# A change to a kernel

A Trainium2 kernel in Tile for eight cores. Each change is traced through the code before it is run; then its result is given, and at the end why.

## The reference

~~~python
import numpy as np
import jax
import jax.numpy as jnp
def _softmax(x, axis=-1):
    return jax.nn.softmax(x, axis=axis)
def _gelu(x):
    return jax.nn.gelu(x, approximate=True)
def _silu(x):
    return jax.nn.silu(x)
def _sigmoid(x):
    return jax.nn.sigmoid(x)
def _layernorm(x, axis=-1, eps=1e-05):
    m = jnp.mean(x, axis=axis, keepdims=True)
    v = jnp.var(x, axis=axis, keepdims=True)
    return (x - m) / jnp.sqrt(v + eps)
def _scatter_add(tgt, idx, src, axis=0):
    return tgt.at[idx].add(src)
def _segment_sum(src, seg, n):
    return jax.ops.segment_sum(src, seg, n)
kernel_name = 'mk_adj_resnorm_d1_adj_r2_d3861d'
def setup_float32(seed: int=0):
    np.random.seed(seed)
    _w = jnp.asarray
    def _rec_inputs():
        import jax
        import jax.numpy as jnp
        _gk = jax.random.key(0)
        x = 7.22e-05 + 1 * jax.random.normal(jax.random.fold_in(_gk, 1), (32, 256, 128), jnp.float32)
        _w = (1.0 + jnp.arange(256, dtype=jnp.float32)) ** (-0.5)
        _w = _w / _w.mean()
        _pij = jnp.clip(0.015625 * _w[:, None] * _w[None, :], 0.0, 1.0)
        _a = jax.random.uniform(jax.random.fold_in(_gk, 2), (32, 256, 256)) < _pij
        _a = jnp.logical_or(_a, jnp.swapaxes(_a, -1, -2))
        _a = jnp.logical_or(_a, jnp.eye(256, dtype=bool))
        _af = _a.astype(jnp.float32)
        adj = _af
        return (x, adj)
    x, adj = _rec_inputs()
    def _L0_gnn_setup():
        import jax, jax.numpy as jnp
        import numpy as np
        from jax import lax
        DIM = 128
        EPS = 1e-05
        def _bn(h, g, b, m, v):
            scale = g / jnp.sqrt(v + EPS)
            return h * scale[None, :, None] + (b - m * scale)[None, :, None]
        def _conv1d(h, w, pad):
            return lax.conv_general_dilated(h, w, window_strides=(1,), padding=[(pad, pad)], dimension_numbers=('NCH', 'OIH', 'NCH'))
        key = jax.random.key(0)
        ks = jax.random.split(key, 16)
        bs, n, d = (16, 1024, DIM)
        s = 0.05
        return {'x': jax.random.normal(ks[0], (bs, n, d), jnp.float32), 'mask': jnp.ones((bs, n, n), jnp.float32), 'w_se': jax.random.normal(ks[1], (3, d), jnp.float32) * s, 'b_se': jnp.zeros((3,), jnp.float32), 'conv1_w': jax.random.normal(ks[2], (d, d, 1), jnp.float32) * s, 'bn1_g': jnp.ones((d,), jnp.float32), 'bn1_b': jnp.zeros((d,), jnp.float32), 'bn1_m': jnp.zeros((d,), jnp.float32), 'bn1_v': jnp.ones((d,), jnp.float32), 'conv2_w': jax.random.normal(ks[3], (d, d, 17), jnp.float32) * s, 'bn2_g': jnp.ones((d,), jnp.float32), 'bn2_b': jnp.zeros((d,), jnp.float32), 'bn2_m': jnp.zeros((d,), jnp.float32), 'bn2_v': jnp.ones((d,), jnp.float32), 'w_msg': jax.random.normal(ks[4], (d, d), jnp.float32) * s, 'b_msg': jnp.zeros((d,), jnp.float32), 'w_ih': jax.random.normal(ks[5], (3 * d, 2 * d), jnp.float32) * s, 'b_ih': jnp.zeros((3 * d,), jnp.float32), 'w_hh': jax.random.normal(ks[6], (3 * d, d), jnp.float32) * s, 'b_hh': jnp.zeros((3 * d,), jnp.float32)}
    _L0_gnn_all = _L0_gnn_setup()
    _L0_gnn_in = {k: v for k, v in _L0_gnn_all.items() if k in ('w_se', 'b_se', 'conv1_w', 'bn1_g', 'bn1_b', 'bn1_m', 'bn1_v', 'conv2_w', 'bn2_g', 'bn2_b', 'bn2_m', 'bn2_v', 'w_msg', 'b_msg', 'w_ih', 'b_ih', 'w_hh', 'b_hh')}
    del _L0_gnn_all
    return {'x': x, 'adj': adj, 'L0_gnn_w_se': _L0_gnn_in['w_se'], 'L0_gnn_b_se': _L0_gnn_in['b_se'], 'L0_gnn_conv1_w': _L0_gnn_in['conv1_w'], 'L0_gnn_bn1_g': _L0_gnn_in['bn1_g'], 'L0_gnn_bn1_b': _L0_gnn_in['bn1_b'], 'L0_gnn_bn1_m': _L0_gnn_in['bn1_m'], 'L0_gnn_bn1_v': _L0_gnn_in['bn1_v'], 'L0_gnn_conv2_w': _L0_gnn_in['conv2_w'], 'L0_gnn_bn2_g': _L0_gnn_in['bn2_g'], 'L0_gnn_bn2_b': _L0_gnn_in['bn2_b'], 'L0_gnn_bn2_m': _L0_gnn_in['bn2_m'], 'L0_gnn_bn2_v': _L0_gnn_in['bn2_v'], 'L0_gnn_w_msg': _L0_gnn_in['w_msg'], 'L0_gnn_b_msg': _L0_gnn_in['b_msg'], 'L0_gnn_w_ih': _L0_gnn_in['w_ih'], 'L0_gnn_b_ih': _L0_gnn_in['b_ih'], 'L0_gnn_w_hh': _L0_gnn_in['w_hh'], 'L0_gnn_b_hh': _L0_gnn_in['b_hh']}
def reference_float32(x, adj, L0_gnn_w_se, L0_gnn_b_se, L0_gnn_conv1_w, L0_gnn_bn1_g, L0_gnn_bn1_b, L0_gnn_bn1_m, L0_gnn_bn1_v, L0_gnn_conv2_w, L0_gnn_bn2_g, L0_gnn_bn2_b, L0_gnn_bn2_m, L0_gnn_bn2_v, L0_gnn_w_msg, L0_gnn_b_msg, L0_gnn_w_ih, L0_gnn_b_ih, L0_gnn_w_hh, L0_gnn_b_hh):
    import jax
    import jax.numpy as jnp
    def _L0_gnn_ref(x, mask, w_se, b_se, conv1_w, bn1_g, bn1_b, bn1_m, bn1_v, conv2_w, bn2_g, bn2_b, bn2_m, bn2_v, w_msg, b_msg, w_ih, b_ih, w_hh, b_hh):
        import jax, jax.numpy as jnp
        import numpy as np
        from jax import lax
        DIM = 128
        EPS = 1e-05
        def _bn(h, g, b, m, v):
            scale = g / jnp.sqrt(v + EPS)
            return h * scale[None, :, None] + (b - m * scale)[None, :, None]
        def _conv1d(h, w, pad):
            return lax.conv_general_dilated(h, w, window_strides=(1,), padding=[(pad, pad)], dimension_numbers=('NCH', 'OIH', 'NCH'))
        d = x.shape[-1]
        xc = jnp.transpose(x, (0, 2, 1))
        h = _bn(_conv1d(xc, conv1_w, 0), bn1_g, bn1_b, bn1_m, bn1_v)
        h = jax.nn.relu(h)
        h = _bn(_conv1d(h, conv2_w, 8), bn2_g, bn2_b, bn2_m, bn2_v)
        x_conv = jnp.transpose(jax.nn.relu(h + xc), (0, 2, 1))
        s = x @ w_se.T + b_se
        sq = jnp.sum(s * s, axis=-1)
        dist = sq[:, :, None] + sq[:, None, :] - 2.0 * jnp.einsum('bnd,bmd->bnm', s, s)
        A = jnp.exp(-dist) * mask
        msg = jax.nn.relu(x @ w_msg.T + b_msg)
        x_nmp = jnp.einsum('bnm,bmd->bnd', A, msg)
        x_in = jnp.concatenate([x_conv, x_nmp], axis=-1)
        gi = x_in @ w_ih.T + b_ih
        gh = x @ w_hh.T + b_hh
        gi_r, gi_z, gi_n = (gi[..., :d], gi[..., d:2 * d], gi[..., 2 * d:])
        gh_r, gh_z, gh_n = (gh[..., :d], gh[..., d:2 * d], gh[..., 2 * d:])
        r = jax.nn.sigmoid(gi_r + gh_r)
        z = jax.nn.sigmoid(gi_z + gh_z)
        nn_ = jnp.tanh(gi_n + r * gh_n)
        return (1.0 - z) * nn_ + z * x
    x = _layernorm(x + _L0_gnn_ref(x, adj, L0_gnn_w_se, L0_gnn_b_se, L0_gnn_conv1_w, L0_gnn_bn1_g, L0_gnn_bn1_b, L0_gnn_bn1_m, L0_gnn_bn1_v, L0_gnn_conv2_w, L0_gnn_bn2_g, L0_gnn_bn2_b, L0_gnn_bn2_m, L0_gnn_bn2_v, L0_gnn_w_msg, L0_gnn_b_msg, L0_gnn_w_ih, L0_gnn_b_ih, L0_gnn_w_hh, L0_gnn_b_hh), axis=-1)
    return x
_drawn_inputs = setup_float32
def setup_float32(seed=0):
    import zlib
    import numpy as np
    out = dict(_drawn_inputs(seed))
    spreads = {'L0_gnn_b_se': (0.0, 2.0),
     'L0_gnn_bn1_g': (1.0, 0.6),
     'L0_gnn_bn1_b': (0.0, 0.462),
     'L0_gnn_bn1_m': (0.0, 0.418),
     'L0_gnn_bn1_v': (1.0, 0.6),
     'L0_gnn_bn2_g': (1.0, 0.6),
     'L0_gnn_bn2_b': (0.0, 0.7),
     'L0_gnn_bn2_m': (0.0, 0.644),
     'L0_gnn_bn2_v': (1.0, 0.6),
     'L0_gnn_b_msg': (0.0, 0.278),
     'L0_gnn_b_ih': (0.0, 0.295),
     'L0_gnn_b_hh': (0.0, 0.371)}
    factors = {}
    for name, (base, spread) in spreads.items():
        noise = np.random.default_rng([zlib.crc32(name.encode()), seed]).standard_normal(out[name].shape)
        drawn = base * np.exp(spread * noise) if base else spread * noise
        out[name] = jnp.asarray(drawn.astype(out[name].dtype))
    for name, factor in factors.items():
        out[name] = (out[name] * factor).astype(out[name].dtype)
    return out
def setup_inputs():
    return {k: jnp.asarray(v).astype(jnp.bfloat16) for k, v in setup_float32(0).items()}
def reference(**inputs):
    out = reference_float32(**{k: v.astype(jnp.float32) for k, v in inputs.items()})
    return jax.tree.map(lambda v: v.astype(jnp.bfloat16), out)
~~~

## The kernel

This version passes the check below.

~~~python
import concourse.bass as bass
import concourse.tile as tile
from concourse import mybir
from concourse.libnrt import PhysicalAddress, get_dma_mask_from_physical, logical_to_physical_core_id
from concourse.masks import make_identity
ACT = mybir.ActivationFunctionType
ALU = mybir.AluOpType
AX = mybir.AxisListType
BF = mybir.dt.bfloat16
F32 = mybir.dt.float32
I32 = mybir.dt.int32
NB, N, D, TAPS = 4, 256, 128, 17
T = NB * N
EPS = 1e-5
def input_shard_spec():
    eight = ("core_a", "core_b", "hbm")
    return {"x": (eight, None, None), "adj": (eight, None, None)}
def kernel(tc, ins, outs):
    nc = tc.nc
    I = {k.replace("L0_gnn_", ""): v for k, v in ins.items()}
    out = outs[0]
    ET = mybir.EngineType
    with (
        tc.sbuf_pool(name="sb", bufs=1) as P,
        tc.tile_pool(name="ps", bufs=1, space=bass.MemoryType.PSUM) as PS,
        nc.allow_non_contiguous_dma("bias columns"),
    ):
        y = P.tile([128, NB, 2, D], BF, name="y")
        gather = [P.tile([128, 8, 2 * D], BF, name=f"gather{b}") for b in range(NB)]
        with tc.manual_schedule(engines={ET.PE, ET.Activation, ET.DVE, ET.Pool, ET.SP}):
            nc.vector.memset(gather[3][:], 0.0)
            compute(tc, nc, I, P, PS, y, gather, out)
def compute(tc, nc, I, P, PS, y, gather, out):
    V = nc.vector
    col = lambda a: a.rearrange("(g p) -> p g", p=128)
    cb = P.tile([128, 16], BF, name="cb")
    xT = P.tile([128, T], BF, name="xT")
    nc.sync.dma_start_transpose(xT[:], I["x"].rearrange("b n d -> (b n) d"))
    wse3 = P.tile([128, 3], BF, name="wse3")
    nc.scalar.dma_start(out=wse3[:], in_=I["w_se"].rearrange("c d -> d c"))
    w2 = P.tile([128, D, TAPS], BF, name="w2")
    nc.scalar.dma_start(out=w2[:, 0:64, :], in_=I["conv2_w"][:, 0:64, :])
    nc.scalar.dma_start(out=cb[:, 6:7], in_=col(I["bn1_b"]))
    nc.scalar.dma_start(out=w2[:, 64:128, :], in_=I["conv2_w"][:, 64:128, :])
    ri = P.tile([128, 1], I32, name="ri")
    nc.gpsimd.iota(ri[:], [[0, 1]], base=0, channel_multiplier=1)
    nc.gpsimd.dma_start(out=cb[:, 0:1], in_=col(I["bn1_v"]))
    nc.gpsimd.dma_start(out=cb[:, 2:3], in_=col(I["bn1_g"]))
    nc.gpsimd.dma_start(out=cb[:, 4:5], in_=col(I["bn1_m"]))
    ident = P.tile([128, 128], BF, name="ident")
    make_identity(nc, ident[:])
    nc.gpsimd.dma_start(out=cb[:, 1:2], in_=col(I["bn2_v"]))
    w1T = P.tile([128, D], BF, name="w1T")
    nc.sync.dma_start_transpose(w1T[:], I["conv1_w"].rearrange("o i k -> o (i k)"))
    nc.sync.dma_start(out=cb[:, 5:6], in_=col(I["bn2_m"]))
    nc.sync.dma_start(out=cb[:, 7:8], in_=col(I["bn2_b"]))
    nc.sync.dma_start(out=cb[:, 3:4], in_=col(I["bn2_g"]))
    bmsg = P.tile([128, D], BF, name="bmsg")
    nc.sync.dma_start(out=bmsg[:], in_=I["b_msg"].rearrange("(r d) -> r d", r=1).broadcast_to([128, D]))
    wmT = P.tile([128, D], BF, name="wmT")
    nc.sync.dma_start_transpose(wmT[:], I["w_msg"][:, :])
    adjT = P.tile([128, 2, NB * N], BF, name="adjT")
    nc.sync.dma_start_transpose(adjT[:], I["adj"].rearrange("b n m -> (b n) m"))
    wa = P.tile([1, 1], F32, name="wa")
    nc.scalar.activation(wa[:], ident[0:1, 0:1], ACT.Exp)
    whT = P.tile([128, 3 * D], BF, name="whT")
    nc.sync.dma_start_transpose(whT[:], I["w_hh"][:, :])
    wiT = P.tile([128, 2, 3 * D], BF, name="wiT")
    nc.sync.dma_start_transpose(wiT[:], I["w_ih"][:, :])
    nc.sync.dma_start(out=cb[:, 8:11], in_=col(I["b_ih"]))
    nc.sync.dma_start(out=cb[:, 11:14], in_=col(I["b_hh"]))
    warm = P.tile([128, 512], BF, name="warm")
    V.memset(warm[:], -1.0)
    ones = P.tile([128, 128], BF, name="ones")
    nc.gpsimd.memset(ones[:], 1.0)
    mhalf = P.tile([128, 2], F32, name="mhalf")
    nc.gpsimd.memset(mhalf[:], -0.5)
    leps = P.tile([128, 1], F32, name="leps")
    nc.gpsimd.memset(leps[:], (EPS / D) ** 0.5)
    eps = P.tile([128, 1], F32, name="eps")
    nc.gpsimd.memset(eps[:], EPS)
    wp = PS.tile([128, 512], F32, name="wp", tag="c", bufs=2)
    def spin(n, cols=512):
        for _ in range(n):
            nc.tensor.matmul(wp[:, 0:cols], warm[:, 0:128], warm[:, 0:cols], start=True, stop=True)
    spin(6)
    rm = P.tile([128, 1], I32, name="rm")
    V.tensor_single_scalar(rm[:], ri[:], 31, op=ALU.bitwise_and)
    rf = P.tile([128, 1], F32, name="rf")
    V.tensor_copy(rf[:], rm[:])
    K = P.tile([128, 16], F32, name="K")
    kc = lambda i: K[:, i : i + 1]
    isS, g2, g5, g8, g11, neg, loN, cN, t1, cM, oneM, isS2 = [kc(i) for i in range(12)]
    V.tensor_single_scalar(isS, rf[:], 2.5, op=ALU.is_lt)
    V.tensor_single_scalar(g2, rf[:], 2.5, op=ALU.is_gt)
    V.tensor_single_scalar(g5, rf[:], 5.5, op=ALU.is_gt)
    V.tensor_single_scalar(g8, rf[:], 8.5, op=ALU.is_gt)
    V.tensor_single_scalar(g11, rf[:], 11.5, op=ALU.is_gt)
    V.tensor_scalar(neg, isS, 1.0, None, op0=ALU.subtract)
    V.tensor_sub(loN, g5, g8)
    V.tensor_sub(oneM, g2, g8)
    V.tensor_scalar(isS2, isS, 2.0, None, op0=ALU.mult)
    V.scalar_tensor_tensor(t1, g5, -1.0, loN, op0=ALU.mult, op1=ALU.subtract)
    V.tensor_scalar(cN, t1, 1.0, None, op0=ALU.add)
    V.scalar_tensor_tensor(t1, g11, -2.0, g8, op0=ALU.mult, op1=ALU.add)
    V.tensor_add(cM, t1, isS2)
    b1 = P.tile([128, 1], F32, name="b1")
    wS = P.tile([128, 11, 3], BF, name="wS")
    V.tensor_copy(wS[:], wse3[:].unsqueeze(1).broadcast_to([128, 11, 3]))
    wSf = wS[:].rearrange("p a c -> p (a c)")
    sp = PS.tile([128, N], F32, name="sp", tag="g", bufs=4)
    for b in range(NB):
        nc.tensor.matmul(sp[32 * b : 32 * b + 32, :], wSf[:, 0:32], xT[:, b * N : (b + 1) * N], start=True, stop=True)
    ve = P.tile([128, 2], F32, name="ve")
    rs = P.tile([128, 2], F32, name="rs")
    sc = P.tile([128, 2], F32, name="sc")
    bb = P.tile([128, 2], F32, name="bb")
    def bn_scale(i):
        k = slice(i, i + 1)
        nc.gpsimd.tensor_scalar(ve[:, k], cb[:, k], EPS, None, op0=ALU.add)
        nc.gpsimd.tensor_tensor(rs[:, k], ve[:, k], mhalf[:, k], op=ALU.pow)
        nc.gpsimd.tensor_mul(sc[:, k], cb[:, 2 + i : 3 + i], rs[:, k])
    bn_scale(0)
    nc.gpsimd.tensor_mul(b1[:], cb[:, 4:5], sc[:, 0:1])
    nc.gpsimd.tensor_sub(b1[:], cb[:, 6:7], b1[:])
    cen = P.tile([128, 128], BF, name="cen")
    V.tensor_scalar(cen[:], ident[:], -1.0 / D, None, op0=ALU.add)
    cen2 = P.tile([128, 128], BF, name="cen2")
    V.tensor_scalar(cen2[:], cen[:], 2.0, None, op0=ALU.mult)
    cenm = P.tile([128, 128], BF, name="cenm")
    V.tensor_scalar(cenm[:], cen[:], -1.0, None, op0=ALU.mult)
    h = P.tile([128, NB, 2, N // 2], BF, name="h")
    hp = []
    for i in range(2):
        p = PS.tile([128, 512], F32, name="p1", tag="g", bufs=4)
        nc.tensor.matmul(p[:], w1T[:], xT[:, i * 512 : (i + 1) * 512], start=True, stop=True)
        hp.append(p)
    def conv1_out(i):
        nc.scalar.activation(h[:, 2 * i : 2 * i + 2].rearrange("p b c j -> p b j c"), hp[i][:].rearrange("p (b j c) -> p b j c", b=2, c=2), ACT.Relu, bias=b1[:], scale=sc[:, 0:1])
    conv1_out(0)
    sb = P.tile([128, N], BF, name="sbf")
    V.tensor_copy(sb[:], sp[:])
    u = P.tile([128, N], BF, name="u")
    V.tensor_scalar(u[:], sb[:], neg, isS, op0=ALU.mult, op1=ALU.add)
    pq = P.tile([128, N], F32, name="pq")
    V.tensor_mul(pq[:], u[:], sb[:])
    fh = P.tile([128, N], BF, name="fh")
    tn = P.tile([128, N], F32, name="tn")
    tm = P.tile([128, N], F32, name="tm")
    V.tensor_copy(fh[:], pq[:])
    nc.gpsimd.tensor_scalar(tn[:], pq[:], loN, g8, op0=ALU.mult, op1=ALU.add)
    nc.gpsimd.tensor_scalar(tm[:], pq[:], g11, oneM, op0=ALU.mult, op1=ALU.add)
    bn_scale(1)
    nc.gpsimd.tensor_mul(bb[:, 1:2], cb[:, 5:6], sc[:, 1:2])
    nc.gpsimd.tensor_sub(bb[:, 1:2], cb[:, 7:8], bb[:, 1:2])
    gb = P.tile([128, 4], F32, name="gb")
    def gate_bias():
        nc.gpsimd.tensor_add(gb[:, 0:2], cb[:, 8:10], cb[:, 11:13])
        nc.gpsimd.tensor_scalar(gb[:, 1:2], gb[:, 1:2], -1.0, None, op0=ALU.mult)
        nc.gpsimd.tensor_copy(gb[:, 2:3], cb[:, 10:11])
        nc.gpsimd.tensor_copy(gb[:, 3:4], cb[:, 13:14])
    fn = P.tile([128, N], BF, name="fn")
    fm = P.tile([128, N], BF, name="fm")
    spin(1)
    w2T = P.tile([128, TAPS, D], BF, name="w2T")
    wP = P.tile([128, 9, D], BF, name="wP")
    wQ = P.tile([128, 9, D], BF, name="wQ")
    hs = P.tile([128, NB, N // 2], BF, name="hs")
    taps = list(range(0, TAPS, 2)) + list(range(1, TAPS, 2))
    for g, (k0, kn) in enumerate(((0, 3), (3, 3), (6, 3), (9, 4), (13, 4))):
        p = PS.tile([128, 4, D], BF, name="pw", **(dict(tag="t", bufs=2) if g < 2 else dict(tag="g", bufs=4)))
        for k in range(k0, k0 + kn):
            nc.tensor.transpose(p[:, k - k0, :], w2[:, :, taps[k]], ident[:])
        if g == 0:
            V.tensor_copy(w2T[:, k0 : k0 + kn, :], p[:, 0:kn, :])
            V.tensor_add(hs[:, 0:2], h[:, 0:2, 0, :], h[:, 0:2, 1, :])
        elif g == 2:
            V.tensor_copy(w2T[:, k0 : k0 + kn, :], p[:, 0:kn, :])
        else:
            nc.scalar.copy(w2T[:, k0 : k0 + kn, :], p[:, 0:kn, :])
    conv1_out(1)
    V.scalar_tensor_tensor(fn[:], fh[:], cN, tn[:], op0=ALU.mult, op1=ALU.add)
    V.scalar_tensor_tensor(fm[:], fh[:], cM, tm[:], op0=ALU.mult, op1=ALU.add)
    V.tensor_sub(wP[:, 0:4, :], w2T[:, 9:13, :], w2T[:, 0:4, :])
    V.tensor_sub(wP[:, 4:8, :], w2T[:, 13:17, :], w2T[:, 4:8, :])
    V.tensor_scalar(wP[:, 8, :], w2T[:, 8, :], -1.0, None, op0=ALU.mult)
    V.tensor_sub(wQ[:, 1:9, :], w2T[:, 9:17, :], w2T[:, 1:9, :])
    V.tensor_scalar(wQ[:, 0, :], w2T[:, 0, :], -1.0, None, op0=ALU.mult)
    xc = P.tile([128, T], BF, name="xc")
    conv_p = {}
    H = N // 2
    def conv2(b0, nb, part, between=None, at=1):
        bs = slice(b0, b0 + nb)
        if part == "T":
            conv_p[b0] = [PS.tile([128, nb, H], F32, name="pT", tag="c", bufs=2)]
        elif b0 == 3 or part == "P":
            pc = PS.tile([128, 2 if b0 < 3 else 1, nb, H], F32, name="p" + part, tag="c", bufs=2)
            conv_p[b0] += [pc[:, 0]] if b0 == 3 else [pc[:, 0], pc[:, 1], pc]
        if part == "T":
            dst, w, src = conv_p[b0][0][:], w2T, hs[:, bs, :]
        else:
            c = "PQ".index(part)
            dst, w, src = conv_p[b0][1 + c], (wP, wQ)[c], h[:, bs, 1 - c, :]
        for m in range(-4, 5):
            if m == at and between:
                between()
            lo, hi = max(0, -m), min(H, H - m)
            nc.tensor.matmul(dst[:, :, lo:hi], w[:, m + 4, :], src[:, :, lo + m : hi + m], start=(m == -4 and (b0 == 3 or part != "Q")), stop=(m == 4), skip_group_check=True)
    tx = {}
    def conv_t(b0, nb):
        t = P.tile([128, nb, H], F32, name="tsb", bufs=2)
        nc.scalar.activation(t[:], conv_p[b0][0][:], ACT.Identity, bias=bb[:, 1:2], scale=sc[:, 1:2])
        tx[b0] = P.tile([128, 2, nb, H], F32, name="tx", bufs=2)
        xv = xT[:, b0 * N : (b0 + nb) * N].rearrange("p (b j c) -> p c b j", b=nb, c=2)
        nc.gpsimd.tensor_add(tx[b0][:], xv, t[:].unsqueeze(1).broadcast_to([128, 2, nb, H]))
    def conv_out(b0, nb):
        xo = xc[:, b0 * N : (b0 + nb) * N].rearrange("p (b j c) -> p c b j", b=nb, c=2)
        a = P.tile([128, 2, nb, H], F32 if nb == 2 else BF, name=f"ca{nb}", bufs=2)
        V.scalar_tensor_tensor(a[:], conv_p[b0][3][:], sc[:, 1:2], tx[b0][:], op0=ALU.mult, op1=ALU.add)
        if nb == 2:
            nc.scalar.activation(xo, a[:], ACT.Relu)
        else:
            V.tensor_relu(xo, a[:])
    half = {}
    def conv_half(b, c):
        a = half[b, c] = P.tile([128, H], BF, name="cah", bufs=2)
        V.scalar_tensor_tensor(a[:], conv_p[b][1 + c][:, 0, :], sc[:, 1:2], tx[b][:, c, 0, :], op0=ALU.mult, op1=ALU.add)
    def half_out(b, c):
        V.tensor_relu(xc[:, b * N + c : (b + 1) * N : 2], half[b, c][:])
    msg = P.tile([128, 8, D], BF, name="msg")
    pm = []
    def messages():
        for i in range(2):
            p = PS.tile([128, 4, D], F32, name="pm", tag="t", bufs=2)
            for c in range(4):
                k = 4 * i + c
                nc.tensor.matmul(p[:, c, :], xT[:, k * 128 : (k + 1) * 128], wmT[:], start=(c == 0), stop=False, skip_group_check=True)
            pm.append(p)
    def msg_bias(i):
        row = slice(64 * i, 64 * i + 1)
        nc.tensor.matmul(pm[i][:], ones[row, :], bmsg[row, :].unsqueeze(1).broadcast_to([1, 4, D]), start=False, stop=True, skip_group_check=True)
        if i == 0:
            nc.scalar.activation(msg[:, 0:4, :], pm[0][:], ACT.Relu)
        else:
            V.tensor_relu(msg[:, 4:8, :], pm[1][:])
    xn = P.tile([128, T], BF, name="xn")
    am = P.tile([128, NB, 2, N], BF, name="am")
    def dist():
        ps = []
        for b in range(NB):
            p = PS.tile([128, 2, N], F32, name="pd", tag="g", bufs=4)
            ps.append(p)
        msg_bias(0)
        msg_bias(1)
        for mc in range(2):
            for b in range(NB):
                nc.tensor.matmul(
                    ps[b][:, mc, :],
                    fm[32 * b : 32 * b + 15, mc * 128 : (mc + 1) * 128],
                    fn[32 * b : 32 * b + 15, :],
                    start=True, stop=True,
                )
        for b in range(NB):
            e = P.tile([128, 2, N], BF, name="e", bufs=4)
            nc.scalar.activation(e[:], ps[b][:], ACT.Exp)
            V.tensor_mul(am[:, b], e[:], adjT[:, :, b * N : (b + 1) * N])
    def nmp(h):
        q = PS.tile([128, 2, N], F32, name="pn", tag="t", bufs=2)
        for i in range(2):
            b = 2 * h + i
            for mc in range(2):
                nc.tensor.matmul(q[:, i, :], msg[:, 2 * b + mc, :], am[:, b, mc, :], start=(i == 0 and mc == 0), stop=(mc == 1), skip_group_check=True)
        V.tensor_copy(xn[:, h * 512 : (h + 1) * 512], q[:].rearrange("p a n -> p (a n)"))
    G = lambda g: slice(g * D, (g + 1) * D)
    def mm(p, w, r, start, stop):
        nc.tensor.matmul(p, w, r, start=start, stop=stop, skip_group_check=True)
    class Piece:
        def __init__(self, b, c=None):
            self.b, self.c, self.g = b, c, None
            self.n = N if c is None else N // 2
            self.ts = slice(b * N, (b + 1) * N) if c is None else slice(b * N + c, (b + 1) * N, 2)
    def x_r(o):
        o.A = PS.tile([128, 2, o.n], F32, name="pA", tag="g", bufs=4)
        o.B = PS.tile([128, 2, o.n], F32, name="pB", tag="g", bufs=4)
        mm(o.A[:, 0, :], whT[:, G(0)], xT[:, o.ts], True, False)
        mm(o.A[:, 1, :], whT[:, G(2)], xT[:, o.ts], False, True)
    def x_z(o):
        mm(o.B[:, 1, :], whT[:, G(1)], xT[:, o.ts], True, False)
    def n_r(o):
        mm(o.A[:, 0, :], wiT[:, 1, G(0)], xn[:, o.ts], False, False)
    def n_z(o):
        mm(o.B[:, 1, :], wiT[:, 1, G(1)], xn[:, o.ts], False, False)
    def n_n(o):
        mm(o.B[:, 0, :], wiT[:, 1, G(2)], xn[:, o.ts], False, False)
    def post_r(o):
        mm(o.A[:, 0, :], wiT[:, 0, G(0)], xc[:, o.ts], False, True)
    def post_z(o):
        mm(o.B[:, 1, :], wiT[:, 0, G(1)], xc[:, o.ts], False, True)
    def post_n(o):
        mm(o.B[:, 0, :], wiT[:, 0, G(2)], xc[:, o.ts], False, True)
    def gru_x(o):
        x_r(o)
        x_z(o)
    def gru_n(o):
        n_r(o)
        n_n(o)
        n_z(o)
    def gru_post(o):
        post_r(o)
        post_z(o)
        post_n(o)
    def gate_r(o):
        o.r = P.tile([128, o.n], BF, name="r", bufs=2)
        nc.scalar.activation(o.r[:], o.A[:, 0, :], ACT.Sigmoid, bias=gb[:, 0:1])
    def gate_z(o):
        o.z = P.tile([128, o.n], BF, name="omz", bufs=2)
        nc.scalar.activation(o.z[:], o.B[:, 1, :], ACT.Sigmoid, bias=gb[:, 1:2], scale=-1.0)
    def gate(o):
        gate_r(o)
        gate_z(o)
    def rest(o, pe=False):
        o.v = P.tile([128, o.n], BF if pe else F32, name="vb" if pe else "v", bufs=2)
        V.scalar_tensor_tensor(o.v[:], o.A[:, 1, :], gb[:, 3:4], o.r[:], op0=ALU.add, op1=ALU.mult)
        if not pe:
            V.tensor_add(o.v[:], o.B[:, 0, :], o.v[:])
            o.pre = o.v[:]
    def rest_pe(o):
        mm(o.B[:, 0, :], ident[:], o.v[:], False, True)
        o.pre = o.B[:, 0, :]
    def cand(o):
        o.m = P.tile([128, o.n], BF, name="n", bufs=2)
        nc.scalar.activation(o.m[:], o.pre, ACT.Tanh, bias=gb[:, 2:3])
    def early(o):
        o.w = P.tile([128, o.n], BF, name="w", bufs=2)
        V.tensor_mul(o.w[:], o.z[:], xT[:, o.ts])
    def late(o):
        o.t = P.tile([128, o.n], BF, name="tt", bufs=2)
        V.tensor_mul(o.t[:], o.z[:], o.m[:])
    def blend(o):
        bd(o)
        bt(o)
    def bd(o):
        o.d = P.tile([128, o.n], BF, name="d", bufs=2)
        V.tensor_sub(o.d[:], o.m[:], xT[:, o.ts])
    def bt(o):
        o.t = P.tile([128, o.n], BF, name="tt", bufs=2)
        V.tensor_mul(o.t[:], o.z[:], o.d[:])
    def ln_x(o):
        if o.b == 3:
            o.qs = [PS.tile([128, D], F32, name="py", tag="c", bufs=2)[:] for i in range(2)]
        else:
            o.q = PS.tile([128, 2, D], F32, name="py", tag="t", bufs=2)
            o.qs = [o.q[:, i, :] for i in range(2)]
        for i in range(2):
            nc.tensor.matmul(o.qs[i], xT[:, o.b * N + i : (o.b + 1) * N : 2], cen2[:], start=(o.b == 3 or i == 0), stop=False, skip_group_check=True)
    x2 = P.tile([128, 2 * N], BF, name="x2")
    def total(o):
        o.s = P.tile([128, o.n], BF, name="s", bufs=2)
        V.tensor_add(o.s[:], x2[:, o.ts], o.t[:])
    def ln_s(o):
        o.q = PS.tile([128, 2, D], F32, name="py", tag="t", bufs=2)
        for i in range(2):
            nc.tensor.matmul(o.q[:, i, :], o.s[:, i::2], cen[:], start=(i == 0), stop=True, skip_group_check=True)
    def ln_w(o):
        for i in range(2):
            nc.tensor.matmul(o.qs[i], o.w[:, i::2], cenm[:], start=False, stop=False, skip_group_check=True)
    def ln_t(o):
        for i in range(2):
            nc.tensor.matmul(o.qs[i], o.t[:, i::2], cen[:], start=False, stop=True, skip_group_check=True)
    def ln_sq(o, i):
        if i == 0:
            o.ss = P.tile([128, 2], F32, name="ss", bufs=2)
        j = P.tile([128, D], BF, name="junk", bufs=2)
        nc.scalar.activation(j[:], o.q[:, i, :], ACT.Square, bias=leps[:], scale=D**-0.5, accum_out=o.ss[:, i : i + 1])
    def ln_pow(o, i=slice(0, 2)):
        if o.g is None:
            o.g = P.tile([128, 2], F32, name="gl", bufs=2)
        nc.gpsimd.tensor_tensor(o.g[:, i], o.ss[:, i], mhalf[:, i], op=ALU.pow)
    def ln_var(o):
        o.st = P.tile([128, 2, 6], F32, name="st")
        o.mv = P.tile([128, 2, 2], F32, name="mv")
        for i in range(2):
            V.bn_stats(o.st[:, i, :], o.qs[i])
        for i in range(2):
            V.bn_aggr(o.mv[:, i, :], o.st[:, i, :])
        o.g = P.tile([128, 2], F32, name="sd")
        nc.scalar.activation(o.g[:], o.mv[:, :, 1], ACT.Sqrt, bias=eps[:])
    def ln_root(o):
        V.reciprocal(o.g[:], o.g[:])
        V.tensor_scalar(y[:, o.b, 0, :], o.qs[0], o.g[:, 0:1], None, op0=ALU.mult)
        nc.scalar.activation(y[:, o.b, 1, :], o.qs[1], ACT.Copy, scale=o.g[:, 1:2])
    def ln_stat(o):
        for i in range(2):
            ln_sq(o, i)
        ln_pow(o)
    def ln_out(o):
        V.tensor_mul(y[:, o.b], o.q[:], o.g[:].unsqueeze(2).broadcast_to([128, 2, D]))
    conv2(0, 2, "T")
    conv_t(0, 2)
    messages()
    dist()
    conv2(0, 2, "P")
    nc.gpsimd.tensor_add(hs[:, 2:4], h[:, 2:4, 0, :], h[:, 2:4, 1, :])
    conv2(0, 2, "Q")
    gate_bias()
    nc.gpsimd.tensor_scalar(x2[:], xT[:, 0 : 2 * N], 2.0, None, op0=ALU.mult)
    nc.scalar.activation(wa[:], warm[0:1, 0:1], ACT.Sigmoid)
    conv_out(0, 2)
    nmp(0)
    nmp(1)
    with tc.collective(replica_groups=[list(range(8))], shared_outs=[g[:] for g in gather], sems=NB + 1) as cc:
        out_v = out.rearrange("(r b) (p c) d -> b p r (c d)", r=8, c=2)
        def arms(*engines):
            for arm in tc.SwitchCoreId(engines):
                rank = arm.logical % 8
                phys = lambda r: logical_to_physical_core_id(arm.logical - rank + r, arm.node_id_4, trn_type="TRN2")
                masks = [get_dma_mask_from_physical(phys(r), phys(0)) for r in range(1, 8)]
                yield rank, PhysicalAddress.from_phys(phys(0), node_id=arm.node_id_4), masks
        def push(b):
            for rank, root, masks in arms(mybir.EngineType.Pool):
                if rank:
                    mask = masks[rank - 1]
                    cc.remote_dma(gather[b][:, rank, :] if not(b==3 and False) else gather[b][:, rank, 0:128], y[:, b].rearrange("p c d -> p (c d)") if not (b==3 and False) else y[:, b].rearrange("p c d -> p (c d)")[:,0:128], remote_sem=cc.sems[b], pid=root.pnc, routing_id=root.rid, dma_engine_mask=mask, local_sem=cc.sems[NB])
                    if b == NB - 1:
                        cc.wait_inc(cc.sems[NB], NB * bin(mask).count("1"), acquire_for_writing=[y[:]], block_collective=True)
                elif b == 0:
                    cc.wait_entry_barrier(synchronizes=[g[:] for g in gather])
        def own(b):
            for rank, root, masks in arms(mybir.EngineType.SP):
                if not rank:
                    nc.sync.dma_start(out=out_v[b, :, 0], in_=y[:, b].rearrange("p c d -> p (c d)"))
        def store(b):
            for rank, root, masks in arms(mybir.EngineType.Pool, mybir.EngineType.SP):
                if not rank:
                    cc.wait_inc(cc.sems[b], sum(bin(m).count("1") for m in masks), acquire=[gather[b][:]])
                    nc.sync.dma_start(out=out_v[b, :, 1:8], in_=gather[b][:, 1:8, :])
        o0, o1, o2, o3 = (Piece(b) for b in range(NB))
        gru_x(o0)
        gru_x(o1)
        gru_n(o0)
        gru_post(o0)
        gru_n(o1)
        gru_post(o1)
        gate(o0)
        rest(o0)
        gate(o1)
        rest(o1)
        conv2(2, 1, "T")
        conv_t(2, 1)
        conv2(2, 1, "P")
        conv2(2, 1, "Q")
        cand(o0)
        cand(o1)
        gru_x(o2)
        conv2(3, 1, "T")
        conv_t(3, 1)
        blend(o0)
        conv_out(2, 1)
        bd(o1)
        total(o0)
        bt(o1)
        gru_n(o2)
        post_r(o2)
        post_z(o2)
        gate(o2)
        total(o1)
        rest(o2, True)
        conv2(3, 1, "P", lambda: ln_s(o0))
        ln_stat(o0)
        conv2(3, 1, "Q", lambda: ln_s(o1), -2)
        post_n(o2)
        rest_pe(o2)
        ln_stat(o1)
        cand(o2)
        conv_half(3, 0)
        early(o2)
        conv_half(3, 1)
        half_out(3, 0)
        half_out(3, 1)
        x_r(o3)
        n_r(o3)
        x_z(o3)
        n_z(o3)
        ln_out(o0)
        own(0)
        push(0)
        late(o2)
        post_r(o3)
        gate_r(o3)
        n_n(o3)
        post_n(o3)
        post_z(o3)
        gate_z(o3)
        ln_x(o2)
        ln_w(o2)
        ln_t(o2)
        rest(o3, True)
        rest_pe(o3)
        ln_sq(o2, 0)
        ln_pow(o2, slice(0, 1))
        ln_sq(o2, 1)
        cand(o3)
        ln_out(o1)
        own(1)
        push(1)
        ln_pow(o2, slice(1, 2))
        store(0)
        nc.scalar.activation(wa[:], eps[0:1, :], ACT.Sqrt)
        early(o3)
        late(o3)
        ln_x(o3)
        ln_w(o3)
        ln_t(o3)
        ln_out(o2)
        push(2)
        own(2)
        store(1)
        ln_var(o3)
        ln_root(o3)
        push(3)
        store(2)
        own(3)
        store(3)
~~~

## The check

Each version is built for the chip and then run in the instruction-level simulator with its race detector on. The run must end, and the outputs must be finite and agree with the reference within bounds. A version can fail by a data race, a semaphore race, a deadlock, NaN or inf, wrong values, a read of memory that it has not written, or a refusal by the build. The simulator fills memory that was never written with NaN and refuses most reads of bytes that still belong to an earlier tile. Tile gives a tile its slot at its first write; tiles of one tag take their slots in the order in which the code first writes them, while other ready work may be reordered; a deadlock over slots is found when the kernel is built.

## Change 1, to the kernel above

~~~diff
--- before.py
+++ after.py
@@ -519,5 +519,4 @@
         ln_root(o3)
         push(3)
         store(2)
-        own(3)
         store(3)
~~~

### Trace

1. One hunk. The call `own(3)` between `store(2)` and `store(3)` is deleted. It touches: one DMA on the SP queue, issued only on the rank 0 arm, from `y[:, 3]` (SBUF, 128 partitions by 256 bf16) to `out_v[3, :, 0]` in DRAM. No semaphore of `cc.sems`, PSUM bank, pool tag or shape changes. The function `own` itself stays.

2. What did the deleted call write? `own(b)` runs `nc.sync.dma_start(out=out_v[b, :, 0], in_=y[:, b].rearrange("p c d -> p (c d)"))` under `if not rank`. With `out_v = out.rearrange("(r b) (p c) d -> b p r (c d)", r=8, c=2)`, the output has 32 batches, r = 8, b = 4. Index `[3, :, 0]` is r = 0, b = 3, so batch 0*4 + 3 = 3, all 256 rows (128 p by 2 c), 128 columns: 32768 elements.

3. Does another line write batch 3? Run `store` by hand. `store(0)` writes `out_v[0, :, 1:8]`: batches 4, 8, ..., 28. `store(1)` writes batches 5, 9, ..., 29. `store(2)` writes 6, 10, ..., 30. `store(3)` writes `out_v[3, :, 1:8]`: batches 7, 11, ..., 31. The slice starts at r = 1 each time, so r = 0 is never covered by `store`.

4. The remaining `own` calls: `own(0)` writes batch 0, `own(1)` batch 1, `own(2)` batch 2. Together with step 3 that gives 3 + 28 = 31 batches out of 32. Batch 3 has no writer.

5. Could `push(3)` deliver it another way? `push` has `if rank:` around `cc.remote_dma(gather[b][:, rank, :] ...)`, with ranks 1 to 7 sending to the root. On rank 0 it only reaches `elif b == 0: cc.wait_entry_barrier(...)`, which for b = 3 is not taken. So rank 0 sends nothing for b = 3, and its `y[:, 3]` is left in SBUF. Slot 0 of `gather[3]` is filled by `nc.vector.memset(gather[3][:], 0.0)` but is not stored either, since `store(3)` reads `gather[b][:, 1:8, :]`.

6. Is the output written elsewhere? `out` is passed to `compute`, and its only use there is `out_v`. On ranks other than 0 neither `own` nor `store` issues a DMA. The result is therefore gathered at rank 0 alone, and no other core fills batch 3.

7. Does the removal disturb waits? `own` contains no `wait_inc` and increments none of `cc.sems`. `store(3)` still waits on `cc.sems[3]` for the sum of the mask bits of the seven senders, and each sender's `push(3)` is untouched. The local wait `cc.wait_inc(cc.sems[NB], NB * bin(mask).count("1"), acquire_for_writing=[y[:]], block_collective=True)` counts four pushes, still four. The SP wait for `y[:, 3]` from `ln_root(o3)` goes with the deleted DMA; no later line on SP relied on it, because `store(3)` reads `gather[3]`. No deadlock or semaphore race follows.

8. Does a race appear? One reader of `y` is gone and nothing is added. `y[:, 3]` on rank 0 is written by the `V.tensor_scalar` and `nc.scalar.activation` of `ln_root` and then unread there. On other ranks `push(3)` reads it as before. No new pair of accesses arises.

9. What does the check meet in batch 3? No instruction reads those DRAM bytes on the chip, so a refused read inside the kernel does not arise from this. The output bytes of batch 3 were never written. The simulator fills memory never written with NaN, and the check asks that outputs be finite. If the output buffer happened to be zeroed beforehand, the values would instead be finite and wrong against a normalised row of unit variance; the stated fill is NaN, which puts the non-finite result first. The build has no printed check for an incompletely written output, and none is assumed.

10. Weighing: the missing 32768 elements at batch 3 are certain on every schedule, since no line covers r = 0, b = 3. Synchronisation is intact, so the run should reach its end, and the failure should appear when the output is inspected: NaN in batch 3, with wrong finite values as the less likely form.

Verdict before the run: it produces NaN or inf (chance of passing: 2 in 100).

### Result

The version gave wrong values.

~~~text
AssertionError: relative error 1.767995e-01 > 2e-2
assert 0.17679948088750902 < 0.02
~~~

## Why change 1 failed

Another version passed the same check. Against the failing version (the hunks that bear on the fault; 3 others are left out):

~~~diff
--- before.py
+++ after.py
@@ -420,20 +419,25 @@
             for rank, root, masks in arms(mybir.EngineType.Pool):
                 if rank:
                     mask = masks[rank - 1]
-                    cc.remote_dma(gather[b][:, rank, :] if not(b==3 and False) else gather[b][:, rank, 0:128], y[:, b].rearrange("p c d -> p (c d)") if not (b==3 and False) else y[:, b].rearrange("p c d -> p (c d)")[:,0:128], remote_sem=cc.sems[b], pid=root.pnc, routing_id=root.rid, dma_engine_mask=mask, local_sem=cc.sems[NB])
+                    cc.remote_dma(gather[b][:, rank, :], y[:, b].rearrange("p c d -> p (c d)"), remote_sem=cc.sems[2 * b + rank // 4], pid=root.pnc, routing_id=root.rid, dma_engine_mask=mask, local_sem=cc.sems[2 * NB])
                     if b == NB - 1:
-                        cc.wait_inc(cc.sems[NB], NB * bin(mask).count("1"), acquire_for_writing=[y[:]], block_collective=True)
+                        cc.wait_inc(cc.sems[2 * NB], NB * bin(mask).count("1"), acquire_for_writing=[y[:]], block_collective=True)
                 elif b == 0:
                     cc.wait_entry_barrier(synchronizes=[g[:] for g in gather])
         def own(b):
             for rank, root, masks in arms(mybir.EngineType.SP):
                 if not rank:
                     nc.sync.dma_start(out=out_v[b, :, 0], in_=y[:, b].rearrange("p c d -> p (c d)"))
-        def store(b):
+        def stores():
             for rank, root, masks in arms(mybir.EngineType.Pool, mybir.EngineType.SP):
-                if not rank:
-                    cc.wait_inc(cc.sems[b], sum(bin(m).count("1") for m in masks), acquire=[gather[b][:]])
-                    nc.sync.dma_start(out=out_v[b, :, 1:8], in_=gather[b][:, 1:8, :])
+                if rank:
+                    continue
+                for b in range(NB):
+                    for g, rs in enumerate((slice(1, 4), slice(4, 8))):
+                        cc.wait_inc(cc.sems[2 * b + g], sum(bin(m).count("1") for m in masks[rs.start - 1 : rs.stop - 1]), acquire=[gather[b][:, rs, :]])
+                        nc.sync.dma_start(out=out_v[b, :, rs], in_=gather[b][:, rs, :])
+                    if b in (0, 2):
+                        nc.sync.dma_start(out=out_v[b // 2 + 2, :, 0], in_=y[:, b // 2 + 2].rearrange("p c d -> p (c d)"))
         o0, o1, o2, o3 = (Piece(b) for b in range(NB))
         gru_x(o0)
         gru_x(o1)
@@ -513,10 +516,7 @@
         ln_t(o3)
         ln_out(o2)
         push(2)
-        own(2)
-        store(1)
         ln_var(o3)
         ln_root(o3)
         push(3)
-        store(2)
-        store(3)
+        stores()
~~~

Deleting `own(3)` removes the only write of `out_v[3, :, 0]`, which is batch 3 of 32. `own(0)`, `own(1)` and `own(2)` cover three batches with r = 0, and each `store(b)` covers only `1:8`, so 3 + 28 = 31 batches are written. Every wait on `cc.sems` remains, so the run ends and the comparison is reached.

The number fits a missing batch that reads as zeros, although the message names no batch. Rows are layer-normalised, so each batch holds nearly equal energy, and one zeroed batch gives sqrt(1/32) = 0.17678. The reported 0.17680 leaves about 0.003 for the error of the rest: 0.17680² − 0.03125 is about 8e-6.

The passing version restores the write inside `stores()`: for `b in (0, 2)`, `out_v[b // 2 + 2, :, 0]` is stored from `y[:, b // 2 + 2]`, so b = 0 gives index 2 and b = 2 gives index 3. The call `stores()` issues it. This cures the fault. In the original kernel `own(3)` did the same.

The deciding rule, that every output batch needs a writer, comes from the code; the message supplies the finite result. A chip would be harmed too: batch 3 of its output would keep whatever the buffer held before (not run).

The trace in hindsight. Step 9 went wrong, and step 10 carried it on: "the stated fill is NaN, which puts the non-finite result first." It applied the fill for never-written memory to the output tensor in DRAM without checking that the fill covers it. The message contradicts that: a finite relative error was compared with 2e-2, so the unwritten batch did not read as NaN. The check's wording and the message thus disagree for this buffer.

No printed kernel line reads batch 3 on the chip, as step 9 itself says, so only the output buffer's initial content decided between NaN and wrong finite values. Step 9 named the alternative, a zeroed buffer, and put it second. For that case, 31 written batches of 32 already gave sqrt(1/32) = 0.177 before the run, far above the bound.

Steps 2 to 8 recount correctly: 32768 elements, batch 3, 28 + 3 batches, four pushes still counted, and no wait on `cc.sems` removed. The trace named no second fault.

To carry over. When a change removes an output store, count which slices of the output still have a writer. In this check an output slice left unwritten came back finite, with an error near the square root of the missing share, so NaN should not be assumed for it.
